# A change to a kernel

A Trainium2 kernel in raw Bass. Each change is traced through the code before it is run; then its result is given, and at the end why.

## The inputs

From the reference program:

~~~python
kernel_name = 'mk_adj_preln_d2_adj_r2_984c3d'
~~~

The reference program's inputs, by name, type and shape:

~~~text
x: float32 [32, 256, 128]
adj: float32 [256, 256]
L0_gnn_W1: float32 [256, 128]
L0_gnn_b1: float32 [256]
L0_gnn_g1: float32 [256]
L0_gnn_be1: float32 [256]
L0_gnn_W2: float32 [128, 256]
L0_gnn_b2: float32 [128]
L0_gnn_g2: float32 [128]
L0_gnn_be2: float32 [128]
L1_gnn_Wg0: float32 [128, 128]
L1_gnn_bg0: float32 [128]
L1_gnn_Wg1: float32 [128, 128]
L1_gnn_bg1: float32 [128]
L1_gnn_Wih: float32 [4, 512, 128]
L1_gnn_Whh: float32 [4, 512, 128]
L1_gnn_bih: float32 [4, 512]
L1_gnn_bhh: float32 [4, 512]
~~~

## The kernel

This version passes the check below. Parts that the changes do not touch are left out, as marked.

~~~python
import concourse.bass as bass
from concourse import mybir
from contextlib import ExitStack
F32 = mybir.dt.float32
F32R = mybir.dt.float32r
ALU = mybir.AluOpType
ACT = mybir.ActivationFunctionType
AX = mybir.AxisListType
P = 128
KIB = 1024
def gnn_lstm_kernel(nc, x, adj, W1, b1, g1, be1, W2, b2, g2, be2,
                    Wg0, bg0, Wg1, bg1, Wih, Whh, bih, bhh, out):
    B, N, D = x.shape
    TT = N // P
    HH = W1.shape[0] // P
    GB = 4
    NG = B // GB
    GC = GB * N
    BANK = 512
    CHUNKS = NG // 2
    CB = 2 * GB
    SKIP = Wih.shape[0]
    GATES = Wih.shape[1] // P
    RG = TT * GB
    EPS = 1e-5
    R_B1, R_G1, R_BE1 = 0, HH, 2 * HH
    R_B2, R_G2, R_BE2 = 3 * HH, 3 * HH + 1, 3 * HH + 2
    R_BIH = 3 * HH + 3
    R_BHH = R_BIH + SKIP * GATES
    R_BG = R_BHH + SKIP * GATES
    ROWS = R_BG + 2
    ctx = ExitStack()
    with ctx:
# ... lines 34 to 41 left out
        NMAT = 2 * SKIP - 1
# ... lines 43 to 46 left out
        z1 = at("z1", [P, HH, NG, GC], F32, AT_Z)
        h_hi = at("h_hi", [P, CHUNKS, CB * N], F32R, AT_Z)
        h_lo = at("h_lo", [P, CHUNKS, CB * N], F32R, AT_Z + 32 * KIB)
        z2 = at("z2", [P, NG, GC], F32, AT_Z2)
        agg_hi = at("agg_hi", [P, 2, GC], F32R, AT_Z2)
        agg_lo = at("agg_lo", [P, 2, GC], F32R, AT_Z2 + 8 * KIB)
        ones = at("ones", [P, P], F32, AT_Z2 + 16 * KIB)
# ... lines 54 to 59 left out
        w1_hi = at("w1_hi", [P, HH, P], F32R, AT_Z2 + 22 * KIB)
        w1_lo = at("w1_lo", [P, HH, P], F32R, AT_Z2 + 23 * KIB)
        adj_t = at("adj_t", [P, TT, N], F32, AT_Z2 + 24 * KIB)
# ... lines 63 to 79 left out
        st2 = at("st2", [P, 2 * NG, 6], F32, AT_Y)
        st_f = at("st_f", [P, HH, 5, 6], F32, AT_R + 15 * KIB + 768)
        HALF_COUNT = (NG - 2) * GC / 2
        w2_t = at("w2_t", [P, HH, P], F32, AT_R + 14 * KIB)
        raw_a = at("raw_a", [P, TT, N], F32, AT_Z + 48 * KIB)
        a_norm = at("a_norm", [P, TT, N], F32, AT_Z + 50 * KIB)
        raw_1 = at("raw_1", [P, HH, D], F32, AT_Z + 52 * KIB)
        ahat_t = at("ahat_t", [P, TT, N], F32, AT_Z + 54 * KIB)
        lnst1 = at("lnst1", [P, CHUNKS, 2 * RG, 6], F32, AT_Z + 60 * KIB)
        lnt1 = at("lnt1", [P, CHUNKS, 6, 2 * RG], F32, AT_Z + 62 * KIB)
        w1_t = at("w1_t", [P, HH, P], F32, AT_Z + 56 * KIB)
        s_t = at("s_t", [P, 2, GC], F32, AT_S)
        adj_f = at("adj_f", [P, TT, N], F32, AT_S + 12 * KIB)
        agg_t = at("agg_t", [P, 2, GC], F32, AT_Z2)
        raw_l = at("raw_l", [P, NMAT, GATES, D], F32, AT_R)
# ... lines 95 to 101 left out
        adj_hi = sb("adj_hi", [P, TT, N], F32R)
        adj_lo = sb("adj_lo", [P, TT, N], F32R)
# ... lines 104 to 106 left out
        bias_rows = sb("bias_rows", [P, 2, N])
        vec = sb("vec", [P, ROWS])
# ... lines 109 to 113 left out
        bnt = sb("bnt", [P, 4, HH])
# ... lines 115 to 118 left out
        rstd1 = sb("rstd1", [P, CHUNKS, 2 * RG])
        shift1 = sb("shift1", [P, CHUNKS, 2 * RG])
        rstd = sb("rstd", [P, 2, RG])
        shift = sb("shift", [P, 2, RG])
        ps = ctx.enter_context(nc.psum_tensor("ps", [P, 8, BANK], F32))
        def both(first):
            return ps[:, first:first + 2, :].rearrange("p a c -> p (a c)")
        def sem(name):
            return ctx.enter_context(nc.semaphore(name))
        ld_adj, ld_w1, ld_w, ld_vec, ld_lstm = (sem(n) for n in ("ld_adj", "ld_w1", "ld_w", "ld_vec", "ld_lstm"))
        EARLY = 3
        LOADS = [(0, GB // 2), (GB // 2, GB // 2), (GB, GB)] + [(c * CB, CB) for c in range(1, CHUNKS)]
        ld_x = [sem(f"ld_x{n}") for n in range(len(LOADS))]
        BATCHES = [(g * GB, GB) for g in range(EARLY, 4)] + [(c * CB, CB) for c in range(2, CHUNKS)]
        FIRST_STATS = 2 * EARLY + len(BATCHES)
        FIRST_TILES = NG + EARLY
        FIRST_TAILS = NG - EARLY
# ... lines 136 to 141 left out
        vec_ps, w2_ps, w2_sb = sem("vec_ps"), sem("w2_ps"), sem("w2_sb")
        early_ps, early_sb = sem("early_ps"), sem("early_sb")
        w1_whole, ahat_whole = sem("w1_whole"), sem("ahat_whole")
        rs_ps = sem("rs_ps")
        rs_read = sem("rs_read")
# ... lines 147 to 149 left out
        wl_ps, wl_head, wl_done = sem("wl_ps"), sem("wl_head"), sem("wl_done")
        step = sem("step")
# ... lines 152 to 156 left out
        z1_ps, z1_sb = sem("z1_ps"), sem("z1_sb")
        last_ps, last_read, vec_read = sem("last_ps"), sem("last_read"), sem("vec_read")
        bn1_ready, bn2_ready = sem("bn1_ready"), sem("bn2_ready")
        hid_ready, z2_ps, z2_sb = sem("hid_ready"), sem("z2_ps"), sem("z2_sb")
# ... lines 161 to 165 left out
        u_ps, u_head, u_tail = sem("u_ps"), sem("u_head"), sem("u_tail")
        h_ps, h_head, h_tail = sem("h_ps"), sem("h_head"), sem("h_tail")
        gates_ps = sem("gates_ps")
        gates_sb = sem("gates_sb")
        c_ready, tc_ready, h_done = sem("c_ready"), sem("tc_ready"), sem("h_done")
        even_ready, odd_ready = sem("even_ready"), sem("odd_ready")
        out_ps, row_ready, whole_rows = sem("out_ps"), sem("row_ready"), sem("whole_rows")
        out_done = sem("out_done")
        ACT_TILES = RG // 4
# ... lines 175 to 180 stand in the diff
        def half_tiles(v, h):
            return v[:, :, h * HB:(h + 1) * HB, :]
        def batch_rows(first, graphs):
            return slice(first % CB // GB * RG, (first % CB + graphs) // GB * RG)
        def half_of_group(v, h):
            return half_tiles(v.rearrange("p (t b d) -> p t b d", t=TT, b=GB), h)
        STEPS = []
        for w in range(1, SKIP + 1):
            windows = N // w
            parts = -(-windows * CB // BANK)
            for part in range(parts):
                first, end = (-(-windows * k // parts) for k in (part, part + 1))
                for s in range(w):
                    STEPS.append((w, s, part if w == 3 else first, end - first))
# ... lines 195 to 218 left out
        final_unit = (CHUNKS - 1, LAST)
        UNIT, PIECE, ROW_BANK = {}, {}, {}
# ... lines 221 to 247 left out
        def columns(half):
            return slice(half * (BANK // 2), (half + 1) * (BANK // 2))
# ... lines 250 to 253 left out
        def cell_of(c, n):
            w, s, first, count = STEPS[n]
# ... lines 256 to 260 left out
        def by_node(bank):
            return both(bank).rearrange("p (b t) -> p t b", b=GB)
        def seq(t, c, w, s, first, count):
            if w == 1:
                return t[:, c, first * CB:(first + count) * CB].rearrange("p (t b) -> p t b", b=CB)
            node, every = first * w + s, w if w % 2 else w // 2
# ... lines 267 to 272 left out
        def _(sp):
            def load_x(n):
                first, graphs = LOADS[n]
                sp.dma_start(x_row[:, first:first + graphs, :, :],
                             x[first:first + graphs, :, :].rearrange("b (p t) d -> p b t d", t=TT)).then_inc(ld_x[n], 16)
# ... lines 278 to 286 left out
            for w in range(SKIP):
                sp.dma_start(raw_l[:, w, :, :], Wih[w].rearrange("(q p) d -> p q d", p=P)).then_inc(ld_lstm, 16)
            for w in range(1, SKIP):
                sp.dma_start(raw_l[:, SKIP + w - 1, :, :], Whh[w].rearrange("(q p) d -> p q d", p=P)).then_inc(ld_lstm, 16)
            for row, v in ((R_B1, b1), (R_G1, g1), (R_BE1, be1)):
                sp.dma_start(raw_v[row:row + HH, :], v.rearrange("(k p) -> k p", p=P)).then_inc(ld_vec, 16)
            for row, v in ((R_B2, b2), (R_G2, g2), (R_BE2, be2)):
                sp.dma_start(raw_v[row:row + 1, :], v.rearrange("(k p) -> k p", p=P)).then_inc(ld_vec, 16)
            for row, v in ((R_BG, bg0), (R_BG + 1, bg1)):
# ... lines 296 to 298 left out
            for c, t, half in PIECE:
                rows = slice(c * CB + half * GB, c * CB + (half + 1) * GB)
# ... lines 301 to 305 left out
        def _(pool):
# ... lines 307 to 310 left out
            pool.memset(ones[:, :], 1.0).then_inc(const_ready, 1)
            pool.memset(powers[:, :], -0.5).then_inc(const_ready, 1)
            pool.memset(st_f[:, :, 0, 0:4:3], HALF_COUNT).then_inc(const_ready, 1)
            pool.wait_ge(const_ready, 4)
            links = {"value": 0}
            def link(instruction):
                links["value"] = links["value"] + 1
                instruction.then_inc(pstep, 1)
                pool.wait_ge(pstep, links["value"])
            def root(n, dst, v):
                pool.wait_ge(var_ready, n + 1)
                pool.tensor_tensor(dst, v, powers[:, 0:v.shape[-1]], ALU.pow).then_inc(root_ready, 1)
            def layernorm_stats(n, stats, temps, rstd_, shift_, tiles):
# ... lines 324 to 330 left out
                pool.tensor_tensor(sq, diff, diff, ALU.mult)
                pool.tensor_scalar(less_mean2, mean2, -1.0, None, ALU.mult)
                link(pool.tensor_scalar(v4, both_, 4.0 / D, 4.0 * EPS, ALU.mult, ALU.add))
# ... lines 334 to 337 left out
                pool.tensor_tensor(shift_, less_mean2, half_r, ALU.mult)
                pool.tensor_scalar(rstd_, half_r, 2.0, None, ALU.mult).then_inc(stat_ready, 1)
                pool.wait_ge(stat_ready, n + 1)
            def normalise(dst, n, g, rstd_, shift_, tails):
# ... lines 342 to 345 left out
                for m in range(RG - ACT_TILES):
                    t, b = divmod(m, GB)
                    last = pool.tensor_scalar(dst[:, k, t, b, :], x_row[:, g * GB + b, t, :],
                                              rstd_[:, m:m + 1], shift_[:, m:m + 1], ALU.mult, ALU.add)
                last.then_inc(n_ready, 1)
            root(0, deg[:, 4, :], deg[:, 3, :])
            minus_half = powers[:, 0:TT * HB].rearrange("p (t b) -> p t b", b=HB)
            for g in range(EARLY):
                c, k = divmod(g, 2)
                rows = slice(k * RG, (k + 1) * RG)
                for h in range(2):
# ... lines 357 to 361 left out
                    pool.tensor_tensor(shift_, less_mean, root_, ALU.mult).then_inc(stat_ready, 1)
# ... lines 363 to 365 left out
                    for b in range(h * HB, (h + 1) * HB):
                        m = k * RG + b
                        last = pool.tensor_scalar(normed[:, k, 0, b, :], x_row[:, g * GB + b, 0, :],
                                                  rstd1[:, c, m:m + 1], shift1[:, c, m:m + 1], ALU.mult, ALU.add)
                    last.then_inc(n_ready, 1)
            for n, (first, graphs) in enumerate(BATCHES):
                c, rows = first // CB, batch_rows(first, graphs)
                half_r, v4, less_mean2 = (lnt1[:, c, t, rows] for t in (2, 4, 5))
                pool.wait_ge(st_ready, 2 * EARLY + n + 1)
                link(pool.tensor_tensor(half_r, v4, powers[:, 0:v4.shape[-1]], ALU.pow))
                pool.tensor_tensor(shift1[:, c, rows], less_mean2, half_r, ALU.mult)
                pool.tensor_scalar(rstd1[:, c, rows], half_r, 2.0, None, ALU.mult).then_inc(stat_ready, 1)
                pool.wait_ge(stat_ready, 2 * EARLY + n + 1)
# ... lines 379 to 386 stand in the diff
                pool.wait_ge(st_ready, FIRST_STATS + 2 * g + h + 1)
                link(pool.tensor_tensor(root_, v, minus_half, ALU.pow))
                pool.tensor_tensor(shift_, less_mean, root_, ALU.mult).then_inc(stat_ready, 1)
                pool.wait_ge(stat_ready, FIRST_STATS + 2 * g + h + 1)
                pool.wait_ge(y_ready, whole(g))
                for b in range(h * HB, (h + 1) * HB):
                    last = pool.tensor_scalar(normed2[:, g, 0, b, :], x_row[:, g * GB + b, 0, :],
                                              rstd[:, g, b:b + 1], shift[:, g, b:b + 1], ALU.mult, ALU.add)
                last.then_inc(n_ready, 1)
            for g in range(2, NG):
# ... lines 397 to 402 left out
        def _(pe):
            def three(dst, w_hi, w_lo, m_hi, m_lo, start, stop):
                pe.matmul(dst, w_hi, m_hi, start=start, stop=False, skip_group_check=True)
                pe.matmul(dst, w_hi, m_lo, start=False, stop=False, skip_group_check=True)
                return pe.matmul(dst, w_lo, m_hi, start=False, stop=stop, skip_group_check=True)
            def aggregate(k, a_hi, a_lo, done, graphs=range(GB)):
                for b in graphs:
                    for m in range(TT):
                        rows = slice((m * GB + b) * D, (m * GB + b + 1) * D)
                        last = three(ps[:, 2 * k + b // 2, (b % 2) * N:(b % 2 + 1) * N], s_hi[:, k, rows], s_lo[:, k, rows],
                                     a_hi[:, m, :], a_lo[:, m, :], m == 0 and b % 2 == 0, m == TT - 1)
                last.then_inc(done, 1)
            def early_aggregate(g):
                k = g % 2
                for h in range(2):
# ... lines 418 to 420 left out
                    for b in range(h * HB, (h + 1) * HB):
                        for m in range(TT):
                            rows = slice((m * GB + b) * D, (m * GB + b + 1) * D)
                            last = pe.matmul(ps[:, 2 * k + h, (b % 2) * N:(b % 2 + 1) * N], s_t[:, k, rows], ahat_t[:, m, :],
                                             start=m == 0 and b % 2 == 0, stop=m == TT - 1, skip_group_check=True)
                    last.then_inc(early_ps, 1)
            def early_product(g):
                for c in range(2):
                    cols = slice(c * BANK, (c + 1) * BANK)
                    pe.wait_ge(early_sb, 2 * g + c + 1)
                    for hh in range(HH):
                        if g:
                            pe.wait_ge(z1_sb, 2 * (g - 1) + hh + 1)
                        last = pe.matmul(ps[:, 4 + 2 * hh + c, :], w1_t[:, hh, :], agg_t[:, g % 2, cols],
# ... lines 435 to 437 left out
            def weights_1(g, hh, c):
                cols = slice(c * BANK, (c + 1) * BANK)
                return three(ps[:, 4 + 2 * hh + c, :], w1_hi[:, hh, :], w1_lo[:, hh, :],
                             agg_hi[:, g % 2, cols], agg_lo[:, g % 2, cols], True, True)
# ... lines 442 to 448 left out
            def first_product(g):
                pe.wait_ge(agg_tail, g - EARLY + 1)
                for hh in range(HH):
                    pe.wait_ge(z1_sb, 2 * (g - 1) + hh + 1)
                    for c in range(2):
                        last = weights_1(g, hh, c)
                    last.then_inc(z1_ps, 1)
            pe.wait_ge(const_ready, 3)
            pe.wait_ge(ld_adj, 16)
            for t in range(TT):
                for n in range(TT):
                    last = pe.matmul(ps[:, 7, t:t + 1], raw_a[:, n, t:N:TT], ones[:, 0:1], start=n == 0, stop=n == TT - 1)
            last.then_inc(sums_ps, 1)
            for m in range(TT):
                for n in range(TT):
                    last = pe.transpose(ps[:, 0, m * N + n * P:m * N + (n + 1) * P],
                                        raw_a[:, n, m:N:TT], ident[:, :])
            last.then_inc(adj_ps, 1)
            pe.wait_ge(scaled, 1)
            for m in range(TT):
                for n in range(TT):
                    last = pe.transpose(ps[:, 4 + m, n * P:(n + 1) * P],
                                        a_norm[:, n, m:N:TT], ident[:, :])
# ... lines 472 to 487 left out
            for g in range(EARLY, NG - 2):
                aggregate_1(g + 1)
                first_product(g)
            aggregate_1(NG - 1)
            pe.wait_ge(agg_tail, NG - 1 - EARLY)
            pe.wait_ge(ld_vec, 16 * 10)
            pe.transpose(ps[:, 1, 0:ROWS], raw_v[:, :], ident[0:ROWS, 0:ROWS]).then_inc(vec_ps, 1)
            pe.wait_ge(ld_w, 48)
# ... lines 496 to 521 stand in the diff
                for hh in range(HH):
                    pe.wait_ge(hid_ready, HH * (2 * i + k) + hh + 2)
                    for c in range(2):
                        last = pe.matmul(ps[:, 4 + 2 * k + c, :], w2_t[:, hh, :],
# ... lines 526 to 541 stand in the diff
            pe.wait_ge(z2_sb, NG)
            pe.wait_ge(hid_ready, HH * NG + 1)
            for c in range(2):
                for hh in range(HH):
                    last = pe.matmul(ps[:, 6 + c, :], w2_t[:, hh, :], z1[:, hh, NG - 1, c * BANK:(c + 1) * BANK],
                                     start=hh == 0, stop=hh == HH - 1, skip_group_check=True)
                last.then_inc(z2_ps, 1)
            pe.wait_ge(wl_done, 4)
            transpose_lstm(range(4, NMAT))
            def rows_again(k, bank):
                for t in range(TT):
                    for b in range(GB):
                        last = pe.transpose(ps[:, bank + t, b * D:(b + 1) * D],
                                            y_col[:, k, b * N + t * P:b * N + (t + 1) * P], ident[:, :])
                last.then_inc(y_ps, 1)
            for k, h in ((k, h) for k in range(2) for h in range(2)):
# ... lines 558 to 560 left out
                for t in range(TT):
                    for b in range(HB):
                        first = (h * HB + b) * N + t * P
                        last = pe.transpose(ps[:, (4, 2)[k] + h, (t * HB + b) * D:(t * HB + b + 1) * D],
                                            y_col[:, k, first:first + P], ident[:, :])
                last.then_inc(y_ps, 1)
            def first_aggregate(k, h):
                pe.wait_ge(n_act, FIRST_TILES + 2 * k + h + 1)
                pe.wait_ge(n_head, FIRST_TILES + 2 * k + h + 1)
                for b in range(h * HB, (h + 1) * HB):
                    for m in range(TT):
                        rows = slice((m * GB + b) * D, (m * GB + b + 1) * D)
                        last = pe.matmul(ps[:, 2 * k + h, (b % 2) * N:(b % 2 + 1) * N], s_t[:, k, rows], adj_f[:, m, :],
                                         start=m == 0 and b % 2 == 0, stop=m == TT - 1, skip_group_check=True)
                last.then_inc(agg2_ps, 1)
            def rows_first(g, bank):
                pe.wait_ge(y_ready, whole(g))
                rows_again(g % 2, bank)
# ... lines 579 to 586 left out
            def first_weights(i, k):
                pe.wait_ge(seeded_1, 2 * i + k + 1)
                for c in range(2):
                    pe.wait_ge(agg2_tail, 2 * (2 * i + k) + c + 1)
                    dst = ps[:, 4 + 2 * k + c, :]
                    cols = slice(c * BANK, (c + 1) * BANK)
                    three(dst, wg_hi[:, :], wg_lo[:, :], g_hi[:, k, cols], g_lo[:, k, cols],
                          False, True).then_inc(r_ps, 1)
            def second_weights(i, k, rows_of):
                if rows_of:
                    pe.wait_ge(x1_ready, whole(rows_of))
                for n in range(GB * TT):
                    if n % 4 == 0:
                        pe.wait_ge(r_sb, 2 * (2 * i + k) + n // 4 + 1)
                    cols = slice(n * P, (n + 1) * P)
                    dst = ps[:, 2 * k + n // 4, (n % 4) * P:(n % 4 + 1) * P]
                    last = pe.matmul(dst, r_t[:, k, cols], wg_1[:, :], start=True, stop=True)
                    if n % 4 == 3:
                        last.then_inc(u_ps, 1)
            def second_aggregate(i, k, graphs=range(GB)):
                pe.wait_ge(seeded_2, 2 * i + k + 1)
                for b in graphs:
                    if b % 2 == 0:
                        pe.wait_ge(u_tail, 2 * (2 * i + k) + b // 2 + 1)
                    for m in range(TT):
                        cols = slice(b * N + m * P, b * N + (m + 1) * P)
                        last = three(ps[:, 4 + 2 * k + b // 2, (b % 2) * N:(b % 2 + 1) * N],
                                     g_hi[:, k, cols], g_lo[:, k, cols],
# ... lines 615 to 640 left out
            pe.wait_ge(z2_sb, 2 + NG)
# ... lines 642 to 646 left out
            pe.wait_ge(wl_done, NMAT)
# ... lines 648 to 668 left out
            def last_unit():
                c, n = final_unit
                w, s, first, count = STEPS[n]
# ... lines 672 to 686 left out
            def unit(c, n, within):
                w, s, first, count = STEPS[n]
                u = UNIT[c, n]
                cols = count * CB
                x_hi, x_lo = (seq(t, c, w, s, first, count) for t in (h_hi, h_lo))
                if w == 1:
                    pe.wait_ge(h_tail, 2 + (2 * c + 2 if u < 2 else NG))
                    if u == 1:
                        pe.wait_ge(h_tail, 2 + NG - 1)
# ... lines 696 to 711 left out
            def whole_rows_out(c, t, half):
                bank = ROW_BANK[c, t, half]
# ... lines 714 to 723 left out
            def rows_out(c, t, half):
# ... lines 725 to 729 left out
                bank = ROW_BANK[c, t, half]
# ... lines 731 to 743 left out
            def next_unit(c, n, within):
                unit(c, n, within)
                u = UNIT[c, n]
                for f in gates_of(n):
                    bank = bank_of(u, f)
# ... lines 749 to 759 left out
        def _(act):
# ... lines 761 to 794 left out
            def early_aggregate_out(g, h):
                cols = slice(h * BANK, (h + 1) * BANK)
                act.wait_ge(early_ps, 2 * g + h + 1)
                act.activation(agg_t[:, g % 2, cols], ps[:, 2 * (g % 2) + h, :], ACT.Copy).then_inc(early_sb, 1)
            def aggregate_head(g):
                act.wait_ge(agg_ps, g - EARLY + 1)
                act.activation(agg_hi[:, g % 2, :], both(2 * (g % 2)), ACT.Copy).then_inc(agg_head, 1)
            def hidden(g):
                for hh in range(HH):
                    act.wait_ge(z1_ps, 2 * g + hh + 1)
                    act.activation(z1[:, hh, g, :], both(4 + 2 * hh), ACT.Copy).then_inc(z1_sb, 1)
            def next_rows_1(g):
                c, k = divmod(g, 2)
                batch = [n for n, (first, graphs) in enumerate(BATCHES) if first <= g * GB < first + graphs][0]
# ... lines 809 to 813 left out
                rows = slice(k * RG, (k + 1) * RG)
# ... lines 815 to 821 left out
            for m in range(TT):
                last = act.activation(adj_t[:, m, :], ps[:, 0, m * N:(m + 1) * N], ACT.Copy)
# ... lines 824 to 826 left out
            act.activation(ahat_t[:, 0, :], ps[:, 4, 0:N], ACT.Identity, scale=dinv[:, 0:1]).then_inc(ahat_whole, 1)
# ... lines 828 to 831 left out
            act.activation(w1_t[:, :, :].rearrange("p k c -> p (k c)"), ps[:, 6, 0:HH * P], ACT.Copy).then_inc(w1_whole, 1)
# ... lines 833 to 839 left out
            act.activation(w1_hi[:, :, :], w1_t[:, :, :], ACT.Copy).then_inc(w1_head, 1)
            act.wait_ge(ahat_whole, TT)
            act.activation(ahat_hi[:, :, :], ahat_t[:, :, :], ACT.Copy).then_inc(ahat_head, 1)
# ... lines 843 to 848 left out
            hidden(EARLY - 2)
            next_rows_1(EARLY)
            for h in range(2):
                early_aggregate_out(EARLY - 1, h)
            next_rows_1(EARLY + 1)
            for g in range(EARLY, NG):
                aggregate_head(g)
                if g == EARLY:
# ... lines 857 to 879 stand in the diff
                for k in range(2):
                    for hh in range(HH):
                        hidden_relu(2 * i + k, hh, slice(0, GC))
                lstm_head(i, ps[:, i, :])
            for n in range(CHUNKS, NMAT):
                lstm_head(n, ps[:, LSTM_BANK[n], :])
            act.wait_ge(bn2_ready, 1)
            def batchnormed(i, k):
                act.wait_ge(y_ps, whole(2 * i + k - 2))
                if 2 * i + k == NG - 1:
                    act.wait_ge(z2_sb, 2 + NG)
                act.activation(y_col[:, k, :], z2[:, 2 * i + k, :], ACT.Identity,
                               bias=sh_a[:, 2:3], scale=sc_a[:, 2:3]).then_inc(y_ready, 1)
            def tanh_c(c, n):
                w, s, first, count = STEPS[n]
                u, cols = UNIT[c, n], count * CB
                act.wait_ge(c_ready, u + 1)
                act.activation(gate[:, u % SLOTS, 2, 0:cols], cell_of(c, n), ACT.Tanh).then_inc(tc_ready, 1)
            def last_gates_in(before):
# ... lines 899 to 902 left out
                def taken(f, half):
                    act.wait_ge(gates_ps, gate_half_at(f, half))
                    col = (w - 1) * GATES + f
                    act.activation(g_[:, f, columns(half)], ps[:, half_bank(f, half), 0:BANK // 2],
                                   ACT.Tanh if f == 2 else ACT.Sigmoid,
                                   bias=lbias[:, col:col + 1]).then_inc(gates_sb, 1)
                def whole_rows_in(c, t, half):
                    act.wait_ge(out_ps, PIECE[c, t, half] + 1)
                    rows = x_row[:, c * CB + half * GB:c * CB + (half + 1) * GB, t, :]
                    act.activation(rows, ps[:, ROW_BANK[c, t, half], :].rearrange("p (b d) -> p b d", b=GB),
                                   ACT.Copy).then_inc(whole_rows, 1)
# ... lines 914 to 929 left out
            def gates_in(c, n, before):
                w, s, first, count = STEPS[n]
                cols, u = count * CB, UNIT[c, n]
                if u >= SLOTS:
                    act.wait_ge(h_done, u - SLOTS + 1)
                for f in gates_of(n):
                    act.wait_ge(gates_ps, GATE_AT[u, f])
                    col = (w - 1) * GATES + f
                    act.activation(gate[:, u % SLOTS, f, 0:cols], ps[:, bank_of(u, f), 0:cols],
# ... lines 939 to 942 left out
            def aggregated_head(i, k):
                act.wait_ge(agg2_ps, whole(2 * i + k))
                for c in range(2):
                    act.activation(g_hi[:, k, c * BANK:(c + 1) * BANK], ps[:, 2 * k + c, :], ACT.Copy).then_inc(agg2_head, 1)
            def first_aggregated_head(k, c):
                act.wait_ge(y_ready, whole(2 + k))
                act.wait_ge(agg2_ps, 2 * k + c + 1)
                act.activation(g_hi[:, k, c * BANK:(c + 1) * BANK], ps[:, 2 * k + c, :], ACT.Copy).then_inc(agg2_head, 1)
            def first_weights_out(i, k):
                for c in range(2):
                    act.wait_ge(r_ps, 2 * (2 * i + k) + c + 1)
                    act.activation(r_t[:, k, c * BANK:(c + 1) * BANK], ps[:, 4 + 2 * k + c, :], ACT.Relu).then_inc(r_sb, 1)
            def seed(layer, k, done):
                act.activation(both(4 + 2 * k).rearrange("p (b t) -> p b t", b=GB),
                               bias_rows[:, layer, :].unsqueeze(1).broadcast_to((P, GB, N)), ACT.Copy).then_inc(done, 1)
# ... lines 958 to 966 left out
            def second_weights_head(i, k):
                for c in range(2):
                    act.wait_ge(u_ps, 2 * (2 * i + k) + c + 1)
                    act.activation(g_hi[:, k, c * BANK:(c + 1) * BANK], ps[:, 2 * k + c, :], ACT.Copy).then_inc(u_head, 1)
# ... lines 971 to 1004 left out
            def first_batchnormed(k, h):
                cols = slice(h * BANK, (h + 1) * BANK)
                act.activation(y_col[:, k, cols], z2[:, k, cols], ACT.Identity,
# ... lines 1008 to 1024 left out
            act.activation(z2[:, NG - 1, :], both(6), ACT.Copy).then_inc(z2_sb, 1)
# ... lines 1026 to 1055 left out
            for i in range(1, CHUNKS):
                graph_layers(i, i + 1 < CHUNKS, i + 3 < CHUNKS)
# ... lines 1058 to 1068 left out
        def _(dve):
            for s in (z2_sb, h_tail):
                dve.sem_inc(s, 2)
            links = {"value": 0}
            def link(instruction):
                links["value"] = links["value"] + 1
                instruction.then_inc(step, 1)
                dve.wait_ge(step, links["value"])
# ... lines 1077 to 1082 left out
                                         scalar=0.0, in1=s_hi[:, k, :].bitcast(F32), op0=ALU.max,
                                         op1=ALU.subtract).then_inc(n_tail, 1)
            def row_stats(i, k):
                for t in range(TT):
                    for b in range(GB):
                        last = dve.bn_stats(lnst[:, k, t * GB + b, :], x_row[:, i * CB + (k * GB + b), t, :])
                last.then_inc(st_ready, 1)
            def batchnorm_affine(n, stats, first, width, rows, done):
                for k, s in enumerate(stats):
# ... lines 1092 to 1098 stand in the diff
                link(dve.tensor_tensor(mu, mean, bias, ALU.add))
                link(dve.tensor_tensor(d, bias, mu, ALU.subtract))
                if n == 1:
                    dve.tensor_copy(w2_t[:, :, :], ps[:, 1, P:P + HH * P].rearrange("p (k c) -> p k c", k=HH)).then_inc(w2_sb, 1)
                dve.wait_ge(root_ready, n + 1)
                link(dve.tensor_tensor(scale, root, gamma, ALU.mult))
                if width == 1:
                    dve.scalar_tensor_tensor(out=shift_, in0=d, scalar=scale, in1=beta, op0=ALU.mult,
                                             op1=ALU.add).then_inc(done, 1)
                else:
                    link(dve.tensor_tensor(d, d, scale, ALU.mult))
                    dve.tensor_tensor(shift_, d, beta, ALU.add).then_inc(done, 1)
            def row_tiles(g, graphs):
                ready = [n for n, (first, count) in enumerate(LOADS) if first <= g * GB + graphs[0] < first + count][0]
                dve.wait_ge(ld_x[ready], 16)
                c, k = divmod(g, 2)
                for b in graphs:
                    for t in range(TT):
                        last = dve.bn_stats(lnst1[:, c, k * RG + t * GB + b, :], x_row[:, g * GB + b, t, :])
# ... lines 1118 to 1120 left out
            def early_affine(g, h):
                c, k = divmod(g, 2)
                rows = slice(k * RG, (k + 1) * RG)
# ... lines 1124 to 1128 left out
                dve.tensor_scalar(half_rows(lnt1[:, c, 5, rows], h), mean, -1.0, None, ALU.mult)
                dve.tensor_scalar(half_rows(lnt1[:, c, 4, rows], h), var, EPS, None, ALU.add).then_inc(st_ready, 1)
            def w1_parts():
                dve.wait_ge(w1_head, 1)
                dve.tensor_tensor(w1_lo[:, :, :], w1_t[:, :, :], w1_hi[:, :, :].bitcast(F32), ALU.subtract).then_inc(w1_ready, 1)
# ... lines 1134 to 1136 left out
            def batch_stats(n):
                first, graphs = BATCHES[n]
                for g in range(first // GB, (first + graphs) // GB):
                    last = row_tiles(g, range(GB))
                link(last)
                c, rows = first // CB, batch_rows(first, graphs)
# ... lines 1143 to 1148 left out
                dve.tensor_tensor(sq, diff, diff, ALU.mult)
                dve.tensor_scalar(less_mean2, mean2, -1.0, None, ALU.mult)
                link(dve.tensor_scalar(v4, both_, 4.0 / D, 4.0 * EPS, ALU.mult, ALU.add))
                dve.tensor_tensor(v4, v4, sq, ALU.add).then_inc(st_ready, 1)
            def aggregate_tail(g):
                dve.wait_ge(agg_head, g - EARLY + 1)
                dve.tensor_tensor(agg_lo[:, g % 2, :], both(2 * (g % 2)), agg_hi[:, g % 2, :].bitcast(F32),
                                  ALU.subtract).then_inc(agg_tail, 1)
            def hidden_stats(g):
                for hh in range(HH):
                    dve.wait_ge(z1_sb, 2 * g + hh + 1)
                    for c in range(2):
                        dve.bn_stats(st1[:, hh, 2 * g + c, :],
                                     z1[:, hh, g, c * BANK:(c + 1) * BANK]).then_inc(step, 1)
                        links["value"] = links["value"] + 1
# ... lines 1164 to 1167 left out
            for t in range(TT):
                last = dve.tensor_tensor(ahat_t[:, t, 0:P], raw_a[:, t, t:N:TT], ident[:, :], ALU.mult)
# ... lines 1170 to 1177 left out
            for t in range(TT):
                block_ = raw_a[:, t, t:N:TT]
# ... lines 1180 to 1182 left out
            for t in range(TT):
                last = dve.tensor_scalar(a_norm[:, t, :], raw_a[:, t, :], dinv[:, t:t + 1], None, ALU.mult)
# ... lines 1185 to 1187 left out
            dve.tensor_scalar(ahat_t[:, 1, :], ps[:, 5, 0:N], dinv[:, 1:2], None, ALU.mult).then_inc(ahat_whole, 1)
# ... lines 1189 to 1200 left out
            for g in range(EARLY, NG - 1):
                aggregate_tail(g)
                if g + 2 < NG:
                    rows_tail(normed, EARLY + g + 2, g % 2)
                hidden_stats(g - 1)
            dve.wait_ge(step, links["value"])
            for hh in range(HH):
                last = dve.bn_aggr(mv[:, hh, :], st1[:, hh, 0:2 * (NG - 2), :])
            link(last)
            dve.wait_ge(const_ready, 5)
            dve.tensor_copy(st_f[:, :, 0, 1:5:3], mv[:, 0:HH, 0:1].broadcast_to((P, HH, 2)))
            link(dve.tensor_scalar(st_f[:, :, 0, 2:6:3], mv[:, 0:HH, 1:2].broadcast_to((P, HH, 2)), HALF_COUNT, None, ALU.mult))
            dve.wait_ge(vec_ps, 1)
            dve.wait_ge(w2_ps, 1)
            dve.tensor_copy(vec[:, :], ps[:, 1, 0:ROWS]).then_inc(vec_read, 1)
# ... lines 1216 to 1233 stand in the diff
            dve.tensor_copy(ident_r[:, :], ident[:, :])
            split(adj_hi[:, :, :], adj_lo[:, :, :], adj_t[:, :, :])
            dve.tensor_copy(adj_f[:, :, :], adj_t[:, :, :])
            dve.wait_ge(ld_w, 48)
            split(wg_hi[:, :], wg_lo[:, :], raw_g[:, 0, :])
            dve.tensor_copy(wg_1[:, :], raw_g[:, 1, :])
            def lstm_tail(n, bank):
                dve.wait_ge(wl_head, n + 1)
# ... lines 1242 to 1267 stand in the diff
                dve.wait_ge(y_ps, whole(2 * i + k))
                g4 = x_row[:, bass.ds(i * CB + k * GB, GB), :, :].rearrange("p b t d -> p t b d")
                dve.tensor_tensor(g4, ps[:, bank:bank + 2, :].rearrange("p t (b d) -> p t b d", b=GB), g4,
                                  ALU.add).then_inc(x1_ready, 1)
            def first_half_group(k, h):
                n = 2 * k + h
                dve.wait_ge(y_ps, n + 1)
                rows = x_row[:, k * GB + h * HB:k * GB + (h + 1) * HB, :, :].rearrange("p b t d -> p t b d")
                link(dve.tensor_tensor(rows, ps[:, (4, 2)[k] + h, :].rearrange("p (t b d) -> p t b d", t=TT, b=HB), rows, ALU.add))
                tiles = [t * GB + b for t in range(TT) for b in range(h * HB, (h + 1) * HB)]
                for m in tiles:
                    last = dve.bn_stats(lnst[:, k, m, :], x_row[:, k * GB + m % GB, m // GB, :])
# ... lines 1280 to 1285 left out
                dve.tensor_scalar(half_rows(lnt[:, k, 5, :], h), mean, -1.0, None, ALU.mult)
                dve.tensor_scalar(half_rows(lnt[:, k, 4, :], h), var, EPS, None, ALU.add).then_inc(st_ready, 1)
            def first_aggregated_tail(k, c):
                cols = slice(c * BANK, (c + 1) * BANK)
                dve.wait_ge(agg2_head, 2 * k + c + 1)
                dve.tensor_tensor(g_lo[:, k, cols], ps[:, 2 * k + c, :], g_hi[:, k, cols].bitcast(F32),
                                  ALU.subtract).then_inc(agg2_tail, 1)
            def aggregated_tail(i, k):
                for c in range(2):
                    cols = slice(c * BANK, (c + 1) * BANK)
                    dve.wait_ge(agg2_head, 2 * (2 * i + k) + c + 1)
                    dve.tensor_tensor(g_lo[:, k, cols], ps[:, 2 * k + c, :], g_hi[:, k, cols].bitcast(F32),
                                      ALU.subtract).then_inc(agg2_tail, 1)
            def second_weights_tail(i, k):
                for c in range(2):
                    cols = slice(c * BANK, (c + 1) * BANK)
                    dve.wait_ge(u_head, 2 * (2 * i + k) + c + 1)
                    dve.tensor_tensor(g_lo[:, k, cols], ps[:, 2 * k + c, :], g_hi[:, k, cols].bitcast(F32),
# ... lines 1304 to 1337 left out
            lstm_tail(6, ps[:, LSTM_BANK[6], :])
# ... lines 1339 to 1359 left out
            for i in range(1, CHUNKS):
                graph_layers(i, i + 1 < CHUNKS, i < CHUNKS - 2)
            def count(instruction):
                links["value"] = links["value"] + 1
                instruction.then_inc(step, 1)
                return links["value"]
            def result(c, n):
                w, s, first, count = STEPS[n]
                return gate[:, UNIT[c, n] % SLOTS, 3, 0:count * CB]
            def h_product(c, n):
# ... lines 1370 to 1372 left out
                if n == LAST:
                    odd = sum_odd[c % 3][:, 1:P:2, :]
                    dve.tensor_tensor(odd, o_.rearrange("p (t b) -> p t b", b=CB), tc_.rearrange("p (t b) -> p t b", b=CB),
                                      ALU.mult).then_inc(h_done, 1)
                    return None
                return count(dve.tensor_tensor(o_, o_, tc_, ALU.mult))
            def h_parts(c, n):
                w, s, first, windows = STEPS[n]
# ... lines 1381 to 1384 left out
            def head_of(c, n, h_there):
                hi, lo, h_ = h_parts(c, n)
                dve.wait_ge(step, h_there)
                return count(dve.tensor_copy(hi, h_))
            def tail_of(c, n, head_there):
                hi, lo, h_ = h_parts(c, n)
                dve.wait_ge(step, head_there)
# ... lines 1392 to 1414 left out
            def last_unit(before):
# ... lines 1416 to 1420 left out
                def new_cell(half, kept):
                    dve.wait_ge(step, kept)
# ... lines 1423 to 1432 left out
                def half_product(half):
                    dve.wait_ge(tc_ready, u + 1 + half)
                    odd = sum_odd[c % 3][:, 1:P:2, half * GB:(half + 1) * GB]
                    dve.tensor_tensor(odd, of_gate(3, half), of_gate(2, half),
                                      ALU.mult).then_inc(h_done, 1)
# ... lines 1438 to 1448 left out
            for kind, *which in ORDER:
# ... lines 1450 to 1456 left out
                w, s, first, windows = STEPS[n]
                cols, u = windows * CB, UNIT[c, n]
# ... lines 1459 to 1466 left out
                if s == 0:
                    dve.tensor_tensor(c_, i_, g_, ALU.mult).then_inc(c_ready, 1)
# ... lines 1469 to 1480 left out
                if s:
                    dve.wait_ge(step, kept_there)
# ... lines 1483 to 1505 left out
~~~

## The check

Each version is built for the chip and then run in the instruction-level simulator with its race detector on. The run must end, and the outputs must be finite and agree with the reference within bounds. A version can fail by a data race, a semaphore race, a deadlock, NaN or inf, wrong values, a read of memory that it has not written, or a refusal by the build. The simulator fills memory that was never written with NaN and refuses most reads of bytes that still belong to an earlier tile. The race detector takes semaphore waits and drains, with what follows from them, as order. Queue order serves between TensorE's matmuls and transposes, except in the row-tile case below; on another engine it does not order a compute instruction's write after an earlier compute instruction's read, whatever the distance. It also counts as data races, when nothing orders them, two engines on one PSUM bank and 32-partition quadrant, reads included; two matmuls from different row tiles of one tiling mode into one bank and quadrant; and two Pool instructions in which different Q7 cores both read or both write the same 16 partitions, the cores being counted from each operand's start partition. A wait on an engine's compute instruction covers its earlier compute instructions. Most reads of SBUF or PSUM bytes last written under another tensor's name are refused, padding included.

## Change 1, to the kernel above

~~~diff
--- before.py
+++ after.py
@@ -175,6 +175,8 @@
         def whole(g):
             return 2 * g + 2 if g < 2 else g + 3
         LSTM_BANK = {4: 3, 5: 0, 6: 1}
+        LAST_BANK = {(NG - 2, 0): 4, (NG - 1, 0): 6, (NG - 2, 1): 4, (NG - 1, 1): 2}
+        EARLY_BANK = {0: 6, 1: 2}
         HB = GB // 2
         def half_rows(v, h):
             return v.rearrange("p (t b) -> p t b", b=GB)[:, :, h * HB:(h + 1) * HB]
@@ -379,8 +381,9 @@
                 for g in range(first // GB, (first + graphs) // GB):
                     rows = slice(g % 2 * RG, (g % 2 + 1) * RG)
                     normalise(normed, EARLY + g, g, rstd1[:, c, rows], shift1[:, c, rows], max(0, g - 2 - EARLY + 1))
-            root(1, bnt[:, 1, 0:HH], bnt[:, 0, 0:HH])
-            root(2, bnt[:, 1, 0:1], bnt[:, 0, 0:1])
+            for hh in range(HH):
+                root(1 + hh, bnt[:, 1, hh:hh + 1], bnt[:, 0, hh:hh + 1])
+            root(1 + HH, bnt[:, 1, 0:1], bnt[:, 0, 0:1])
             for g, h in ((g, h) for g in range(2) for h in range(2)):
                 v, less_mean = (half_rows(lnt[:, g, t, :], h) for t in (4, 5))
                 root_, shift_ = half_rows(rstd[:, g, :], h), half_rows(shift[:, g, :], h)
@@ -496,26 +499,31 @@
             for k in range(HH):
                 last = pe.transpose(ps[:, 1, P + k * P:P + (k + 1) * P], raw_2[:, k * P:(k + 1) * P], ident[:, :])
             last.then_inc(w2_ps, 1)
-            first_product(NG - 2)
+            def last_weights(g, hh):
+                for c in range(2):
+                    cols = slice(c * BANK, (c + 1) * BANK)
+                    three(ps[:, LAST_BANK[g, hh] + c, :], w1_hi[:, hh, :], w1_lo[:, hh, :],
+                          agg_hi[:, g % 2, cols], agg_lo[:, g % 2, cols], True, True).then_inc(last_ps, 1)
+            pe.wait_ge(z1_sb, 2 * (NG - 3) + 1)
+            last_weights(NG - 2, 0)
             pe.wait_ge(agg_tail, NG - EARLY)
-            for hh in range(HH):
-                pe.wait_ge(z1_sb, 2 * (NG - 2) + hh + 1)
-                for c in range(2):
-                    weights_1(NG - 1, hh, c).then_inc(last_ps, 1)
+            pe.wait_ge(z1_sb, 2 * (NG - 3) + 2)
+            last_weights(NG - 1, 0)
+            pe.wait_ge(z1_sb, 2 * (NG - 2) + 1)
+            pe.wait_ge(last_read, 2)
+            last_weights(NG - 2, 1)
+            last_weights(NG - 1, 1)
             def transpose_lstm(matrices):
                 for n in matrices:
                     for q in range(GATES):
                         last = pe.transpose(ps[:, LSTM_BANK.get(n, n), q * P:(q + 1) * P], raw_l[:, n, q, :], ident[:, :])
                     last.then_inc(wl_ps, 1)
             pe.wait_ge(ld_lstm, 16 * NMAT)
-            transpose_lstm((0, 2, 3))
+            transpose_lstm((0,))
             pe.wait_ge(vec_read, 1)
             pe.wait_ge(w2_sb, 1)
-            transpose_lstm((1,))
-            pe.wait_ge(z1_sb, 2 * NG)
-            pe.wait_ge(last_read, 2 * HH)
             for m in range(TT):
-                last = pe.matmul(ps[:, 7, 0:N], ones[:, :], adj_t[:, m, :], start=m == 0, stop=m == TT - 1)
+                last = pe.matmul(ps[:, 1, 0:N], ones[:, :], adj_t[:, m, :], start=m == 0, stop=m == TT - 1)
             last.then_inc(rs_ps, 1)
             def second_product(i, k):
                 pe.wait_ge(z2_sb, 2 * i + k + 1)
@@ -526,16 +534,31 @@
                                          z1[:, hh, 2 * i + k, c * BANK:(c + 1) * BANK],
                                          start=hh == 0, stop=hh == HH - 1, skip_group_check=True)
                 last.then_inc(z2_ps, 1)
-            pe.wait_ge(z2_sb, 1)
-            for hh in range(HH):
+            def early_second(g, hh):
                 for c in range(2):
-                    pe.wait_ge(hid_ready, c + 1 if hh == 0 else HH + 1)
-                    last = pe.matmul(ps[:, 4 + c, :], w2_t[:, hh, :], z1[:, hh, 0, c * BANK:(c + 1) * BANK],
+                    if hh == 0:
+                        pe.wait_ge(hid_ready, 2 * HH - 1 if g else c + 1)
+                    else:
+                        pe.wait_ge(hid_ready, 2 * HH + g)
+                    last = pe.matmul(ps[:, EARLY_BANK[g] + c, :], w2_t[:, hh, :], z1[:, hh, g, c * BANK:(c + 1) * BANK],
                                      start=hh == 0, stop=hh == HH - 1, skip_group_check=True)
-            last.then_inc(z2_ps, 1)
+                if hh == HH - 1:
+                    last.then_inc(z2_ps, 1)
+            pe.wait_ge(z1_sb, 2 * NG - 2)
+            pe.wait_ge(last_read, 4)
+            early_second(0, 0)
+            pe.wait_ge(z1_sb, 2 * NG - 1)
+            pe.wait_ge(last_read, 2 * NG - 8)
+            early_second(1, 0)
+            early_second(0, 1)
+            early_second(1, 1)
+            pe.wait_ge(z1_sb, 2 * NG)
+            second_product(1, 0)
             pe.wait_ge(rs_read, 1)
-            second_product(0, 1)
-            with pe.Fori(1, CHUNKS - 1) as i:
+            pe.wait_ge(z2_sb, 4)
+            transpose_lstm((1, 2, 3))
+            second_product(1, 1)
+            for i in range(2, CHUNKS - 1):
                 for k in range(2):
                     second_product(i, k)
             second_product(CHUNKS - 1, 0)
@@ -857,23 +880,29 @@
                     hidden(g - 1)
                 if g + 2 < NG:
                     next_rows_1(g + 2)
-                if g > EARLY:
+                if EARLY < g < NG - 1:
                     hidden(g - 1)
-            for hh in range(HH):
-                act.wait_ge(last_read, 2 * hh + 2)
-                act.activation(z1[:, hh, NG - 1, :], both(4 + 2 * hh), ACT.Copy).then_inc(z1_sb, 1)
+            def last_hidden(g, hh, there):
+                act.wait_ge(last_ps, there)
+                act.activation(z1[:, hh, g, :], both(LAST_BANK[g, hh]), ACT.Copy).then_inc(z1_sb, 1)
+            last_hidden(NG - 2, 0, 2)
+            last_hidden(NG - 1, 0, 4)
             def lstm_head(n, bank):
-                act.wait_ge(wl_ps, max(n + 1, CHUNKS))
+                act.wait_ge(wl_ps, n + 1)
                 act.activation(wl_hi[:, n, :, :].rearrange("p q c -> p (q c)"), bank, ACT.Copy).then_inc(wl_head, 1)
             def hidden_relu(g, hh, cols):
                 v = z1[:, hh, g, cols]
                 act.activation(v, v, ACT.Relu, bias=sh_a[:, hh:hh + 1], scale=sc_a[:, hh:hh + 1]).then_inc(hid_ready, 1)
             act.wait_ge(bn1_ready, 1)
+            act.wait_ge(z1_sb, 2 * NG - 2)
             for c in range(2):
                 hidden_relu(0, 0, slice(c * BANK, (c + 1) * BANK))
+            last_hidden(NG - 1, 1, 8)
+            hidden_relu(1, 0, slice(0, GC))
+            last_hidden(NG - 2, 1, 6)
+            act.wait_ge(bn1_ready, 2)
             hidden_relu(0, 1, slice(0, GC))
-            for hh in range(HH):
-                hidden_relu(1, hh, slice(0, GC))
+            hidden_relu(1, 1, slice(0, GC))
             lstm_head(0, ps[:, 0, :])
             act.wait_ge(z1_sb, 2 * NG)
             for i in range(1, CHUNKS):
@@ -1092,7 +1121,8 @@
                     last = dve.bn_aggr(mv[:, first + k, :], s)
                 link(last)
                 mean, var = mv[:, first:first + width, 0], mv[:, first:first + width, 1]
-                v, root, mu, d = (bnt[:, t, 0:width] for t in range(4))
+                at_ = first % HH
+                v, root, mu, d = (bnt[:, t, at_:at_ + width] for t in range(4))
                 scale, shift_ = sc_a[:, first:first + width], sh_a[:, first:first + width]
                 dve.tensor_scalar(v, var, EPS, None, ALU.add).then_inc(var_ready, 1)
                 bias, gamma, beta = (vec[:, r:r + width] for r in rows)
@@ -1216,18 +1246,17 @@
             dve.wait_ge(vec_read, 1)
             aggregate_tail(NG - 1)
             for hh in range(HH):
-                dve.wait_ge(z1_sb, 2 * (NG - 2) + hh + 1)
-                for c in range(2):
-                    dve.bn_stats(st_f[:, hh, 1 + c, :], z1[:, hh, NG - 2, c * BANK:(c + 1) * BANK])
-            for hh in range(HH):
-                for c in range(2):
-                    dve.wait_ge(last_ps, 2 * hh + c + 1)
-                    dve.bn_stats(st_f[:, hh, 3 + c, :], ps[:, 4 + 2 * hh + c, :]).then_inc(last_read, 1)
-            dve.wait_ge(last_read, 2 * HH)
-            batchnorm_affine(1, [st_f[:, hh, :, :] for hh in range(HH)], 0, HH, (R_B1, R_G1, R_BE1), bn1_ready)
+                for g in range(NG - 2, NG):
+                    for c in range(2):
+                        there = 4 * hh + 2 * (g - NG + 2) + c + 1
+                        dve.wait_ge(last_ps, there)
+                        dve.bn_stats(st_f[:, hh, 2 * (g - NG + 2) + c + 1, :],
+                                     ps[:, LAST_BANK[g, hh] + c, :]).then_inc(last_read, 1)
+                dve.wait_ge(last_read, 4 * hh + 4)
+                batchnorm_affine(1 + hh, [st_f[:, hh, :, :]], hh, 1, (R_B1 + hh, R_G1 + hh, R_BE1 + hh), bn1_ready)
             dve.wait_ge(rs_ps, 1)
             for layer in range(2):
-                last = dve.tensor_scalar(bias_rows[:, layer, :], ps[:, 7, 0:N], vec[:, R_BG + layer:R_BG + layer + 1], None,
+                last = dve.tensor_scalar(bias_rows[:, layer, :], ps[:, 1, 0:N], vec[:, R_BG + layer:R_BG + layer + 1], None,
                                          ALU.mult)
             last.then_inc(rs_read, 1)
             dve.tensor_tensor(lbias[:, :], vec[:, R_BIH:R_BIH + SKIP * GATES], vec[:, R_BHH:R_BHH + SKIP * GATES], ALU.add)
@@ -1242,26 +1271,29 @@
                 dve.tensor_tensor(wl_lo[:, n, :, :].rearrange("p q c -> p (q c)"), bank,
                                   wl_hi[:, n, :, :].rearrange("p q c -> p (q c)").bitcast(F32),
                                   ALU.subtract).then_inc(wl_done, 1)
-            def second_out(i, k):
+            def second_out(i, k, bank):
                 dve.wait_ge(z2_ps, 2 * i + k + 1)
-                dve.tensor_copy(z2[:, 2 * i + k, :], both(4 + 2 * k)).then_inc(z2_sb, 1)
+                dve.tensor_copy(z2[:, 2 * i + k, :], both(bank)).then_inc(z2_sb, 1)
                 dve.wait_ge(z2_sb, 2 + 2 * i + k + 1)
                 for c in range(2):
                     dve.bn_stats(st2[:, 2 * (2 * i + k) + c, :],
                                  z2[:, 2 * i + k, c * BANK:(c + 1) * BANK]).then_inc(step, 1)
-            with dve.Fori(0, CHUNKS - 1) as i:
-                second_out(i, 0)
-                lstm_tail(i, ps[:, i, :])
-                second_out(i, 1)
+            for g in range(2):
+                second_out(0, g, EARLY_BANK[g])
+            for i in range(1, CHUNKS - 1):
+                second_out(i, 0, 4)
+                lstm_tail(i - 1, ps[:, i - 1, :])
+                second_out(i, 1, 6)
+            lstm_tail(CHUNKS - 2, ps[:, CHUNKS - 2, :])
             lstm_tail(CHUNKS - 1, ps[:, CHUNKS - 1, :])
-            second_out(CHUNKS - 1, 0)
+            second_out(CHUNKS - 1, 0, 4)
             for c in range(2):
                 dve.wait_ge(z2_ps, NG + c)
                 dve.bn_stats(st2[:, 2 * NG - 2 + c, :], ps[:, 6 + c, :]).then_inc(last_stats, 1)
             links["value"] = links["value"] + NG * 2 - 2
             dve.wait_ge(step, links["value"])
             dve.wait_ge(last_stats, 2)
-            batchnorm_affine(2, [st2[:, :, :]], HH, 1, (R_B2, R_G2, R_BE2), bn2_ready)
+            batchnorm_affine(1 + HH, [st2[:, :, :]], HH, 1, (R_B2, R_G2, R_BE2), bn2_ready)
             for n in range(4, 6):
                 lstm_tail(n, ps[:, LSTM_BANK[n], :])
             def add_rows(i, k, bank):
~~~

### Trace

1. The diff, hunk by hunk.
 - `LAST_BANK` and `EARLY_BANK` are new tables of PSUM banks for groups NG-2 and NG-1 and for the early second products.
 - Pool: `root(1)`, `root(2)` become one root per hidden half plus `root(1 + HH)`, on columns of `bnt`.
 - PE: `first_product(NG - 2)` and the last `weights_1` loop become four `last_weights` calls, each signalling `last_ps` per bank. The LSTM transposes are reordered, and the row sums move from bank 7 to bank 1.
 - PE: `early_second` replaces the second products of groups 0 and 1. The dynamic loop becomes a static one.
 - ACT: `hidden(NG-2)` is dropped. `last_hidden` copies banks to `z1` on `last_ps`, and the relu order changes. `lstm_head` waits for `n + 1`.
 - DVE: `bnt` columns are taken at `first % HH`. Statistics for both last groups are read from PSUM with `last_read`, there is one affine per half, and the row-sum read moves to bank 1.
 - DVE: `second_out` takes a bank, `lstm_tail` moves, and the last affine is numbered `1 + HH`.

2. Sizes. `transpose_lstm((0, 2, 3))` then `((1,))`, with heads from `CHUNKS` up to tail 6, give CHUNKS = 4, NG = 8, NMAT = 7. `2 * HH + 2` places in `EARLY_BANK`/`LAST_BANK` agree with HH = 2. GC = 1024 is two banks.

3. `z1_sb` count. `hidden(0)` to `hidden(5)` raise it to 12: the ACT loop gives `hidden(g - 1)` at g = 3, and `EARLY < g < NG - 1` gives g = 4, 5, 6. `last_hidden` then runs (6,0) to 13, (7,0) to 14, (7,1) to 15, (6,1) to 16. The PE waits are 11, 12, 13, 14, 15 and 16, which match these trips.

4. PE bank reuse before the last products.
 - (6,0) writes banks 4 and 5 after `z1_sb` 11, which is `hidden(5)` with hh = 0.
 - (7,0) writes 6 and 7 after `z1_sb` 12.
 - (6,1) overwrites 4 and 5 after `z1_sb` 13 and `last_read` 2, so both readers are finished.
 - (7,1) writes 2 and 3 after `agg_tail` 5, which is the subtract for group 7 and itself follows its `agg_head`.
 These writes close.

5. Which values does `last_ps` take? Two per call, in PE order: (6,0) 1 and 2, (7,0) 3 and 4, (6,1) 5 and 6, (7,1) 7 and 8. DVE's `there = 4 * hh + 2 * (g - NG + 2) + c + 1` gives 1, 2, 3, 4 for hh = 0 and 5 to 8 for hh = 1. They agree.

6. Who reads banks 4 and 5 after (6,0)? DVE: `dve.wait_ge(last_ps, there)` with 1, then 2, then `bn_stats` of `ps[:, 4, :]` and `ps[:, 5, :]`. ACT: `act.wait_ge(last_ps, there)` with 2, then one activation of `both(4)`, covering both banks. Does anything order the two engines? The removed ACT code had `act.wait_ge(last_read, 2 * hh + 2)`, so DVE had finished before ACT read. The new `last_hidden` has no wait on `last_read`.

7. Could another wait order them? ACT's last earlier printed waits in this part are for `aggregate_head(7)` and `hidden(5)`, all upstream of the PE products. A DVE wait for ACT's copy would need `z1_sb` 13, and the new statistics loop has none; the old `dve.wait_ge(z1_sb, 2 * (NG - 2) + hh + 1)` was removed too. DVE's earlier waits, such as `agg_head` 5 in `aggregate_tail(NG - 1)`, cover ACT work before the copy. In the other direction, ACT's next wait on DVE, `bn1_ready`, comes only after both of the first copies. No order exists either way.

8. Does read against read matter? The Trainium skill, on PSUM, states that two engines on the same bank and quadrant at once collide, ScalarE and VectorE reads included, with wrong data for the readers. The check counts it as a race as well. Once `last_ps` is 2, DVE's read of bank 5 and ACT's read of banks 4 and 5 are both released. All 128 partitions are involved, so every quadrant is shared.

9. The same holds for (7,0). At `last_ps` 4 ACT reads banks 6 and 7 while DVE reads them on 3 and 4. For (7,1), banks 2 and 3 at `last_ps` 8 face DVE's reads at 7 and 8; `bn1_ready` 1, awaited earlier by ACT, covers only hh = 0. For (6,1), `last_hidden(NG - 2, 1, 6)` precedes `bn1_ready` 2, so its reads of 4 and 5 are unordered with DVE's hh = 1 statistics.

10. Deadlock? ACT's relus give `hid_ready` (0,0) 1 and 2, (1,0) 3, (0,1) 4, (1,1) 5. `early_second` waits for 1, 2; then `2 * HH - 1` = 3; then 4; then 5. `second_product(1, 0)` waits for `z2_sb` 3, which is the preset 2 plus one copy, and for `hid_ready` 6 and 7, from ACT's i = 1 trip. `transpose_lstm((1, 2, 3))` waits for `z2_sb` 4, both early copies, so banks 2 and 3 are free, and for `rs_read`, so bank 1 is free. `lstm_head(0)` needs `wl_ps` 1 only. No cycle shows.

11. Roots and columns. `batchnorm_affine` with n = 1, 2, 3 raises `var_ready` to 1 + n, and Pool's `root(1)`, `root(2)`, `root(3)` follow, on columns 0, 1 and 0, matching `at_ = first % HH`. The `w2_t` copy stays at n = 1, and PE waits for `w2_sb` before writing bank 1.

12. Weighing. Counts, banks and deadlock close. The missing order between ACT's `last_hidden` and DVE's `bn_stats` on the same banks does not, and it occurs at all four copies, first at banks 4 and 5. Absence of order does not depend on timing for the detector, and it is reached before any output. The forecast is a data race on PSUM banks.

Verdict before the run: it fails with a data race (chance of passing: 4 in 100).

### Result

The version failed with a data race.

~~~text
PsumBankConflict: PSUM bank conflict (core 0): DVE READ(ps) and the earlier Activation READ(ps) both use PSUM bank 4, partitions 0-31, and nothing orders them: the earlier instruction is Activation instruction #63 and engine DVE is only synchronized with Activation instructions through #62.
Prior Instruction I-3319 : ACT Activation wait:S[last_ps]>=2 out=[dt.float32@z1_50_set+6144:[[16384, 128], [1, 1024]]] in=[dt.float32@ps_set+2048:[[4096, 128], [1, 1024]], 0, 1, 0] func=ActivationFunctionType.Copy  update:S[z1_sb]++1
Current Instruction I-4564 : DVE BNStats wait:S[last_ps]>=1 out=[dt.float32@st_f_85_set+6:[[60, 128], [1, 6]]] in=[dt.float32@ps_set+2048:[[4096, 128], [1, 512]]]  update:S[last_read]++1
~~~

## Trying a fix

Steps 6 to 9 found this fault. DVE's I-4564, released by `last_ps` 1, reads bank 4. Activation's I-3319, released by `last_ps` 2, copies banks 4 and 5. DVE is synchronized only through Activation #62, not #63. All four copies share `last_hidden`'s wait.

~~~diff
--- before.py
+++ after.py
@@ -884,5 +884,5 @@
                     hidden(g - 1)
             def last_hidden(g, hh, there):
-                act.wait_ge(last_ps, there)
+                act.wait_ge(last_read, there)
                 act.activation(z1[:, hh, g, :], both(LAST_BANK[g, hh]), ACT.Copy).then_inc(z1_sb, 1)
             last_hidden(NG - 2, 0, 2)
~~~

`last_read` counts the same banks in the same order as `last_ps`, so 2, 4, 8 and 6 each place the copy after DVE's reads, and DVE's own waits carry the matmuls. DVE needs no copy before `last_read` 4. Its later reads need `z1_sb` 13, already released by count 2, so no cycle appears. The remaining risk is a hidden fault in the reordered relus, early products or left-out lines. Chance of passing: 88 in 100.

The patched version passed the check.

The run confirms the cure: each `last_hidden` copy now follows DVE's statistics on its banks, and the reordered relus and early products pass too, though the patched version was not run on a chip. It gives up the overlap of the two reads, which had to go, and the freedom of ACT to copy a bank pair before DVE reads it. On ACT the wait for `last_read` 8 precedes the one for 6, so the latter adds no order. No other printed place needs mending.

## Why change 1 failed

The deciding rule is that ScalarE and VectorE may not read one PSUM bank and quadrant unordered; it comes from the check and from the Trainium skill's PSUM page. Before the change, `act.wait_ge(last_read, 2 * hh + 2)` held each copy of group `NG - 1` behind DVE's reads, and DVE took group `NG - 2` from `z1`. A chip would be harmed where the reads overlap in time: the skill gives that pair as raising `PSUM_COLLISION` and returning mostly wrong data. Not run on a chip.

The trace in hindsight. The forecast was right. Step 6 decided it, with step 7 closing the other ways to get an order. The message's z1 offset 6144 = 6 × 1024 and row of 16384 = 2 × 8 × 1024 confirm step 2's NG = 8, HH = 2 and GC = 1024. Step 3's count to 12 includes `hidden(0)`, whose call is left out. Step 9's three further pairs were not reached by the first run; the patched version orders each by `last_read`. The first run stopped at the conflict and left step 10 open; the patched version ran to the end, so its finding of no deadlock holds with the added waits too.

To carry over. When a change lets ScalarE and VectorE both read one PSUM bank and quadrant, whether or not at the same columns, look for an order between the two readers, direct or through other semaphores, not only for each one's wait on the matmul; removing a reader's semaphore wait can remove that order, and it matters even though neither reader writes the bank.
